# A change to a kernel

A Trainium2 kernel in raw Bass for eight cores. Each change is traced through the code before it is run; then its result is given, and at the end why.

## The inputs

From the reference program:

~~~python
kernel_name = 'mk_seq_postln_d1_jaxref_2048_e5bb43'
def setup_inputs(seed: int = 0):
    np.random.seed(seed)
    _w = jnp.asarray
    def _L0_attn_setup():
        import jax, jax.numpy as jnp
        import numpy as np
        H, KVH, DH = (16, 4, 128)
        EPS = 1e-08
        def _rmsnorm(t, gamma):
            ms = jnp.mean(t * t, axis=-1, keepdims=True)
            return t * jax.lax.rsqrt(ms + EPS) * gamma
        key = jax.random.key(seed)
        ks = jax.random.split(key, 5)
        d = H * DH
        kv_d = KVH * DH
        x = jax.random.normal(ks[0], (2, 2048, d), dtype=jnp.float32)
        Wq = jax.random.normal(ks[1], (d, d), dtype=jnp.float32) * d ** (-0.5)
        Wk = jax.random.normal(ks[2], (d, kv_d), dtype=jnp.float32) * d ** (-0.5)
        Wv = jax.random.normal(ks[3], (d, kv_d), dtype=jnp.float32) * d ** (-0.5)
        Wo = jax.random.normal(ks[4], (d, d), dtype=jnp.float32) * d ** (-0.5)
        q_gamma = jnp.ones((DH,), dtype=jnp.float32)
        k_gamma = jnp.ones((DH,), dtype=jnp.float32)
        return {'x': x, 'Wq': Wq, 'Wk': Wk, 'Wv': Wv, 'Wo': Wo, 'q_gamma': q_gamma, 'k_gamma': k_gamma}
    _L0_attn_in = _L0_attn_setup()
    def _L0_ffn_setup():
        import jax, jax.numpy as jnp
        import numpy as np
        DIM_IN = 2048
        DIM_HIDDEN = 8192
        key = jax.random.key(seed)
        k_x, k_g, k_u, k_d = jax.random.split(key, 4)
        s_in = 1.0 / np.sqrt(DIM_IN)
        s_hid = 1.0 / np.sqrt(DIM_HIDDEN)
        x = jax.random.normal(k_x, (4, 2048, DIM_IN), dtype=jnp.float32)
        w_gate = jax.random.uniform(k_g, (DIM_HIDDEN, DIM_IN), jnp.float32, -s_in, s_in)
        w_up = jax.random.uniform(k_u, (DIM_HIDDEN, DIM_IN), jnp.float32, -s_in, s_in)
        w_down = jax.random.uniform(k_d, (DIM_IN, DIM_HIDDEN), jnp.float32, -s_hid, s_hid)
        return {'x': x, 'w_gate': w_gate, 'w_up': w_up, 'w_down': w_down}
    _L0_ffn_in = _L0_ffn_setup()
    _d = {
        "L0_attn_x": _L0_attn_in["x"],
        "L0_attn_Wq": _L0_attn_in["Wq"],
        "L0_attn_Wk": _L0_attn_in["Wk"],
        "L0_attn_Wv": _L0_attn_in["Wv"],
        "L0_attn_Wo": _L0_attn_in["Wo"],
        "L0_attn_q_gamma": _L0_attn_in["q_gamma"],
        "L0_attn_k_gamma": _L0_attn_in["k_gamma"],
        "L0_ffn_w_gate": _L0_ffn_in["w_gate"],
        "L0_ffn_w_up": _L0_ffn_in["w_up"],
        "L0_ffn_w_down": _L0_ffn_in["w_down"],
    }
    _x0 = _d["L0_attn_x"]
    _d["L0_attn_x"] = jax.random.normal(jax.random.fold_in(jax.random.key(seed), 1), (2, 4096, 2048), dtype=_x0.dtype)
    del _x0
    return _d
~~~

## The kernel

This version passes the check below.

~~~python
import numpy as np
from contextlib import ExitStack
import concourse.bass as bass
import concourse.mybir as mybir
from concourse.bass_utils import run_bass_kernel_spmd
F32 = mybir.dt.float32
F16 = mybir.dt.float16
BF16 = mybir.dt.bfloat16
AX = mybir.AxisListType.X
OP = mybir.AluOpType
ACT = mybir.ActivationFunctionType
B, S, D = 2, 4096, 2048
H, KVH, DH = 16, 4, 128
HID = 8192
NT = 8
NKT = S // 128
NH = NT * H
EPS_RMS = 1e-8
EPS_LN = 1e-5
BIG = 3.0e38
PRING = 12288
TRING = 16384
def item(i):
    hg, s = i // 32, i // 4 % 8
    return hg, s, 7 - s, 4 * hg + i % 4
CH = []
NCH = []
for _i in range(NH):
    _nb = item(_i)[2] + 1
    _kb, _c = 0, 0
    while _kb < _nb:
        _w = 1 if (_nb - _kb) % 2 else 2
        CH.append((_i, _c, _kb, _w))
        _kb += _w
        _c += 1
    NCH.append(_c)
NC = len(CH)
LASTC = [max(n for n in range(NC) if CH[n][0] == i) for i in range(NH)]
MORE = [sum(NCH[j] > 2 for j in range(i + 1)) for i in range(NH)]
PTC = [sum(NCH[j] for j in range(i % 4, i + 1, 4)) for i in range(NH)]
MANY = [sum(NCH[j] > 1 for j in range(i + 1)) for i in range(NH)]
QN = 384
QD = []
_blk = 0
for _n in range(NC):
    _blk += CH[_n][3]
    _prev = QD[-1] if QD else 0
    QD.append(min(QN, int(QN * _blk / (576 * 0.96)), _prev // 16 * 16 + 16))
TM = []
for _n in range(NC):
    _q = QD[_n] - (QD[_n - 1] if _n else 0)
    _w = CH[_n][3]
    TM.append((TM[-1] if TM else 0.0) + (_w * 0.432 + 0.884 * _q if QD[_n] < QN else _w * 0.9))
def upto(times):
    return [sum(t <= TM[n] for t in times) for n in range(NC)]
def span(table, n):
    return range(table[n - 1] if n else 0, table[n])
def when_q(m):
    return TM[min(n for n in range(NC) if QD[n] >= m)]
TEND = [TM[LASTC[i]] for i in range(NH)]
NORM = upto([t + 4.0 for t in TEND])
PV0 = [0]
PVT = []
for _p in range(NH // 2):
    _k = 4 * (item(2 * _p)[2] + 1)
    _len = TEND[2 * _p + 1] - (TEND[2 * _p - 1] if _p else 0.0)
    for _j in range(_k):
        _t = TEND[2 * _p + 1] + (18.0 if _p < 52 else 13.0) + 0.6 * _len * _j / _k
        PVT.append(max(_t, PVT[-1] + (1.5 if _j == 0 else 0.0) if PVT else 0.0))
    PV0.append(PV0[-1] + _k)
VD = upto(PVT)
ZEV = [sum(PV0[p + 1] <= v for p in range(NH // 2)) for v in VD]
QEV = upto([when_q(16 * (u + 1)) for u in range(24)])
XLD = upto([when_q(16 * (u + 1)) + 0.3 for u in range(24)])
_qn = []
for _u in range(24):
    for _j in range(6):
        _qn.append(max(when_q(16 * (_u + 1)) + 5.0 + 1.2 * _j, _qn[-1] if _qn else 0.0))
QNORM = upto(_qn)
QSQ = upto([when_q(16 * (u + 1)) + 2.5 for u in range(24)])
QTR = upto([_qn[6 * u + 5] + 1.0 for u in range(24)])
WPLACE = [0, 1, 2, 3, 4, 0, 1, 2, 3, 5, 6, 4, 0, 1, 2, 3]
WNTH = [WPLACE[:k + 1].count(WPLACE[k]) for k in range(16)]
WFREE = {11: 29, 12: 30, 13: 31, 14: 32, 15: 61}
WQL = upto([60.0, TEND[31] + 20.0, TEND[31] + 50.0, when_q(4 * WFREE[11]) + 0.3,
            TEND[63] + 20.0, TEND[63] + 45.0, TEND[63] + 70.0, when_q(4 * WFREE[15]) + 0.3])
_t3 = TEND[95]
WOL = upto([_t3 + 16.0 + 12.0 * k for k in range(8)])
WOC = upto([_t3 + 16.0 + 12.0 * (k // 4) + 9.0 + 0.8 * (k % 4) for k in range(32)])
FLD = upto([when_q(QN) + 0.3 + 8.0 * k for k in range(5)])
def ring(sizes, cap):
    offs, olds, cur = [], [], 0
    for k, w in enumerate(sizes):
        if cur + w > cap:
            cur = 0
        old = [j for j in range(max(0, k - 40), k)
               if offs[j] < cur + w and cur < offs[j] + sizes[j]]
        live = []
        for j in old:
            if not any(offs[m] < offs[j] + sizes[j] and offs[j] < offs[m] + sizes[m]
                       and offs[m] <= max(offs[j], cur) and
                       offs[m] + sizes[m] >= min(offs[j] + sizes[j], cur + w)
                       for m in range(j + 1, k)):
                live.append(j)
        offs.append(cur)
        olds.append(live)
        cur += w
    return offs, olds
POFF, POLD = ring([512 * (item(i)[2] + 1) for i in range(NH)], PRING)
TOFF, TOLD = ring([1024 * (item(2 * p)[2] + 1) for p in range(NH // 2)], TRING)
def build_program():
    nc = bass.Bass("TRN2", target_bir_lowering=False,
                   dynamic_dma_scratch_size=2048)
    def inp(name, shape):
        return nc.dram_tensor(name, shape, F32, kind="ExternalInput").ap()
    xkv_d = inp("xkv", [8, 4, 128, 4, 512])
    xa_d = inp("xa", [8, 128, 2, 1024])
    xt_d = inp("xt", [NT, 128, 16, 128])
    xq_d = inp("xq", [NT, 128, D])
    wq_d = inp("wq", [16, 128, 4, 512])
    wkv_d = inp("wkv", [8, 128, 2, 1024])
    wo_d = inp("wo", [2, 8, 128, 2, 1024])
    wg_d = inp("wg", [64, 128, 16, 128])
    wu_d = inp("wu", [64, 128, 16, 128])
    wd_d = inp("wd", [64, 128, 4, 512])
    gq_d = inp("gq", [128, DH])
    gk_d = inp("gk", [128, DH])
    mask_d = inp("mask", [128, 512])
    eye_d = nc.inline_tensor(np.eye(128, dtype=np.float32), "eye").ap()
    out_d = nc.dram_tensor("out", [NT * 128, D], F32, kind="ExternalOutput").ap()
    TE, VE, SE, SY, GP = nc.tensor, nc.vector, nc.scalar, nc.sync, nc.gpsimd
    AT_C = 2176
    AT_QZ = AT_C + 3072
    AT_KV = AT_QZ + 32768
    AT_WQ = AT_KV + 65536
    AT_P = AT_WQ + 40960
    AT_XT = AT_P + 24576
    AT_PT = AT_XT + 16384
    AT_EX = AT_PT + 32768
    def at(name, shape, dtype, offset):
        return nc.alloc_sbuf_tensor_at(name, shape, dtype, offset=offset)
    gq = at("gq_s", [128, DH], F32, AT_C)
    gk = at("gk_s", [128, DH], F32, AT_C + 512)
    half = at("half", [128, 4], F32, AT_C + 1024)
    one = at("one", [128, 4], F32, AT_C + 1056)
    mx = at("mx", [128, 8, 4], F32, AT_C + 1088)
    el = at("el", [128, 8, 4], F32, AT_C + 1216)
    ww = at("ww", [128, 8, 4], F32, AT_C + 1344)
    jw = at("jw", [128, 8, 4], F32, AT_C + 1472)
    mm = at("mm", [128, 8], F32, AT_C + 1600)
    ll = at("ll", [128, 8], F32, AT_C + 1632)
    rl = at("rl", [128, 8], F32, AT_C + 1664)
    qs = at("qs", [128, 2, 4], F32, AT_C + 1696)
    qe = at("qe", [128, 2, 4], F32, AT_C + 1728)
    qr = at("qr", [128, 2, 4], F32, AT_C + 1760)
    ks = at("ks", [128, 2, 4], F32, AT_C + 2304)
    ke = at("ke", [128, 2, 4], F32, AT_C + 2336)
    kr = at("kr", [128, 2, 4], F32, AT_C + 2368)
    sa = at("sa", [128, 8, 2], F32, AT_C + 2400)
    sm = at("sm", [128, 8], F32, AT_C + 2464)
    nm = at("nm", [128, 8], F32, AT_C + 2496)
    sv = at("sv", [128, 8], F32, AT_C + 2528)
    se = at("se", [128, 8], F32, AT_C + 2560)
    rs = at("rs", [128, 8], F32, AT_C + 2592)
    sb = at("sb", [128, 8, 4], F32, AT_C + 2624)
    sc = at("sc", [128, 8, 2], F32, AT_C + 2752)
    qz = at("qz", [128, H, 1024], F16, AT_QZ)
    kv = at("kv", [128, KVH, 8192], F16, AT_KV)
    wqr = [at(f"wqr{i}", [128, 4, 512], F32, AT_WQ + 8192 * i if i < 5 else
              AT_KV + 8192 * (i - 5)) for i in range(7)]
    mask32 = at("mask32", [128, 512], F32, AT_EX)
    mask = at("mask_s", [128, 512], BF16, AT_EX + 2048)
    idm32 = at("idm32", [128, 128], F32, AT_EX + 3072)
    idm = at("idm", [128, 128], BF16, AT_EX + 3584)
    q16 = [at(f"q16_{i}", [128, 512], F16, AT_EX + 8192 + 1024 * i) for i in range(2)]
    def sem(name):
        return nc.alloc_semaphore(name)
    d_gam = sem("d_gam")
    d_mask = sem("d_mask")
    s_mask = sem("s_mask")
    s_one = sem("s_one")
    s_half = sem("s_half")
    s_gneg = sem("s_gneg")
    d_wq = [sem(f"d_wq{i}") for i in range(7)]
    d_qt = [sem(f"d_qt{i}") for i in range(2)]
    d_kt = [sem(f"d_kt{i}") for i in range(2)]
    d_xt = [sem(f"d_xt{i}") for i in range(2)]
    s_vev = sem("s_vev")
    s_qn = sem("s_qn")
    s_qsq = sem("s_qsq")
    s_qeps = sem("s_qeps")
    s_qr = sem("s_qr")
    s_qsc = sem("s_qsc")
    def square_q(u, src):
        p = u % 2
        if u >= 2:
            SE.wait_ge(d_qt[p], 16 * (u // 2))
            SE.wait_ge(s_qeps, u - 1)
        for j in range(4):
            sq = SE.activation(q16[p][:, 128 * j:128 * (j + 1)],
                               src[:, 128 * j:128 * (j + 1)], ACT.Square,
                               accum_out=qs[:, p, j:j + 1])
        sq.then_inc(s_qsq, 1)
    def normalise_q(j, u, src):
        p = u % 2
        if j == 0:
            GP.wait_ge(s_qsq, u + 1)
            GP.tensor_scalar(qe[:, p, :], qs[:, p, :], 1.0, DH * EPS_RMS,
                             OP.mult, OP.add).then_inc(s_qeps, 1)
            GP.wait_ge(s_qeps, u + 1)
            GP.tensor_tensor(qr[:, p, :], qe[:, p, :], half[:], op=OP.pow).then_inc(s_qr, 1)
        elif j < 5:
            if j == 1:
                GP.wait_ge(s_qr, u + 1)
            h = j - 1
            GP.tensor_scalar(src[:, 128 * h:128 * (h + 1)], src[:, 128 * h:128 * (h + 1)],
                             qr[:, p, h:h + 1], None, OP.mult).then_inc(s_qsc, 1)
        else:
            GP.wait_ge(s_qsc, 4 * u + 4)
            GP.tensor_tensor(q16[p][:].rearrange("p (a b) -> p a b", a=4),
                             src[:].rearrange("p (a b) -> p a b", a=4),
                             gq[:].unsqueeze(1).broadcast_to([128, 4, DH]),
                             op=OP.mult).then_inc(s_qn, 1)
    def transpose_q(u, hg, s):
        SY.wait_ge(s_qn, u + 1)
        SY.dma_start_transpose(qz[:, 4 * hg:4 * hg + 4, 128 * s:128 * (s + 1)],
                               q16[u % 2][:]).then_inc(d_qt[u % 2], 16)
    xs = [at(f"xs{i}", [128, 2, 1024], F32, (AT_XT if i < 2 else AT_P) + 8192 * (i % 2))
          for i in range(4)]
    x16 = [at(f"x16_{i}", [128, 16, 512], F16, AT_XT if i == 0 else AT_P) for i in range(2)]
    wkv = at("wkv_s", [128, 16, 1024], F16, AT_PT)
    stg = [at(f"stg{i}", [128, 2048], F32, AT_QZ + 8192 + 8192 * i) for i in range(3)]
    q32a = [at(f"q32a{i}", [128, 512], F32,
               (AT_WQ + 3 * 8192 if i < 4 else AT_P + 16384) + 2048 * (i % 4)) for i in range(8)]
    sqk = at("sqk", [128, 512], F32, AT_EX + 4096)
    k16 = [at(f"k16_{i}", [128, 512], F16, AT_EX + 6144 + 1024 * i) for i in range(2)]
    psa = nc.psum_tensor("psa", [128, 8, 512], F32)
    pa = psa.__enter__()
    d_a0 = [sem(f"d_a0_{i}") for i in range(2)]
    d_xa = [sem(f"d_xa{i}") for i in range(4)]
    d_stg = [sem(f"d_stg{i}") for i in range(3)]
    s_wkvc = sem("s_wkvc")
    s_xc = sem("s_xc")
    s_qa = sem("s_qa")
    s_qaev = sem("s_qaev")
    s_qaes = sem("s_qaes")
    s_kvmm = sem("s_kvmm")
    s_ksq = sem("s_ksq")
    s_kred = sem("s_kred")
    s_keps = sem("s_keps")
    s_kr = sem("s_kr")
    s_kn = sem("s_kn")
    def load_stage(m):
        if m >= 3:
            k = m - 3
            if k < 8:
                SE.wait_ge(s_wkvc, k + 1)
            else:
                SE.wait_ge(s_xc, k - 7)
        if m < 8:
            SE.dma_start(stg[m % 3][:], wkv_d[m].rearrange("p a b -> p (a b)")
                         ).then_inc(d_stg[m % 3], 16)
        else:
            SE.dma_start(stg[m % 3][:],
                         xkv_d[(m - 8) // 4, (m - 8) % 4].rearrange("p a b -> p (a b)")
                         ).then_inc(d_stg[m % 3], 16)
    def cast_x(k):
        kb, c = k // 4, k % 4
        VE.wait_ge(d_stg[(k + 8) % 3], 16 * ((k + 8) // 3 + 1))
        if kb < 2 and c == 0:
            VE.wait_ge(s_qa, 6 if kb == 0 else 8)
        if kb >= 2 and c == 0:
            VE.wait_ge(s_kvmm, 4 * (kb - 1))
        VE.tensor_copy(x16[kb % 2][:, 4 * c:4 * c + 4, :],
                       stg[(k + 8) % 3][:]).then_inc(s_xc, 1)
    def front_sync():
        for dc in range(2):
            SY.dma_start(wqr[0][:, dc, :], wq_d[0, :, dc, :]).then_inc(d_a0[dc], 16)
            SY.dma_start(xs[0][:, dc, :], xa_d[0, :, dc, :]).then_inc(d_a0[dc], 16)
        SY.dma_start(wqr[0][:, 2:4, :], wq_d[0, :, 2:4, :]).then_inc(d_wq[0], 16)
        SY.dma_start(xs[1][:], xa_d[1]).then_inc(d_xa[1], 16)
        SY.dma_start(gq[:], gq_d).then_inc(d_gam, 16)
        SY.dma_start(gk[:], gk_d).then_inc(d_gam, 16)
        for b in range(2, 8):
            if b % 2 == 0:
                SY.dma_start(wqr[b // 2][:], wq_d[b // 2]).then_inc(d_wq[b // 2], 16)
            if b >= 4:
                SY.wait_ge(s_qa, b - 3)
            SY.dma_start(xs[b % 4][:], xa_d[b]).then_inc(d_xa[b % 4], 16)
        SY.dma_start(mask32[:], mask_d).then_inc(d_mask, 16)
        SY.dma_start(idm32[:], eye_d).then_inc(d_mask, 16)
        for kt in range(NKT):
            SY.wait_ge(s_kn, kt + 1)
            SY.dma_start_transpose(kv[:, :, 128 * kt:128 * (kt + 1)],
                                   k16[kt % 2][:]).then_inc(d_kt[kt % 2], 16)
            if kt < 8:
                transpose_q(kt, 0, kt)
    def front_scalar():
        SE.wait_ge(d_a0[1], 32)
        for m in range(3):
            load_stage(m)
        for m in range(8):
            SE.wait_ge(d_stg[m % 3], 16 * (m // 3 + 1))
            SE.copy(wkv[:, 2 * m:2 * m + 2, :], stg[m % 3][:]).then_inc(s_wkvc, 1)
            load_stage(m + 3)
        for m in range(11, 15):
            load_stage(m)
        SE.wait_ge(s_qa, 8)
        for j in range(4, 8):
            cp = SE.copy(q32a[j][:], pa[:, j, :])
        cp.then_inc(s_qaes, 1)
        for kt in range(NKT):
            SE.wait_ge(s_kvmm, kt + 1)
            if kt >= 1:
                SE.wait_ge(s_kred, kt)
            SE.activation(sqk[:], pa[:, 2 * (kt % 4), :], ACT.Square).then_inc(s_ksq, 1)
            SE.copy(kv[:, :, 4096 + 128 * kt:4096 + 128 * (kt + 1)],
                    pa[:, 2 * (kt % 4) + 1, :]).then_inc(s_vev, 1)
            if kt < 8:
                if kt == 0:
                    SE.wait_ge(s_qaev, 1)
                if kt == 4:
                    SE.wait_ge(s_qaes, 1)
                square_q(kt, q32a[kt])
            if 15 + kt < 40:
                load_stage(15 + kt)
            if 6 <= kt < 10:
                SE.dma_start(wqr[WPLACE[kt - 2]][:], wq_d[kt - 2]
                             ).then_inc(d_wq[WPLACE[kt - 2]], 16)
            if kt in (28, 29):
                SE.dma_start(xt[kt - 28][:], xt_d[kt - 28]).then_inc(d_xt[kt - 28], 16)
    def front_vector():
        VE.memset(half[:], -0.5).then_inc(s_half, 1)
        VE.memset(one[:], -1.0).then_inc(s_one, 1)
        VE.wait_ge(d_gam, 32)
        VE.tensor_scalar(gq[:], gq[:], -1.0, None, op0=OP.mult).then_inc(s_gneg, 1)
        for k in range(4):
            cast_x(k)
        VE.wait_ge(d_mask, 32)
        VE.tensor_copy(mask[:], mask32[:])
        VE.tensor_copy(idm[:], idm32[:]).then_inc(s_mask, 1)
        VE.wait_ge(s_qa, 8)
        for j in range(4):
            cp = VE.tensor_copy(q32a[j][:], pa[:, j, :])
        cp.then_inc(s_qaev, 1)
        for kt in range(NKT):
            if 4 + kt < 32:
                cast_x(4 + kt)
            p = kt % 2
            VE.wait_ge(s_ksq, kt + 1)
            VE.tensor_reduce(ks[:, p, :], sqk[:].rearrange("p (a b) -> p a b", a=4),
                             axis=AX, op=OP.add).then_inc(s_kred, 1)
            VE.wait_ge(s_kr, kt + 1)
            if kt >= 2:
                VE.wait_ge(d_kt[p], 16 * (kt // 2))
            for h in range(4):
                ap = VE.scalar_tensor_tensor(k16[p][:, 128 * h:128 * (h + 1)],
                                             pa[:, 2 * (kt % 4), 128 * h:128 * (h + 1)],
                                             kr[:, p, h:h + 1], gk[:],
                                             op0=OP.mult, op1=OP.mult)
            ap.then_inc(s_kn, 1)
    def front_gpsimd():
        GP.wait_ge(s_half, 1)
        GP.wait_ge(s_one, 1)
        GP.wait_ge(s_gneg, 1)
        for kt in range(NKT):
            p = kt % 2
            GP.wait_ge(s_kred, kt + 1)
            GP.tensor_scalar(ke[:, p, :], ks[:, p, :], 1.0 / DH, EPS_RMS,
                             OP.mult, OP.add).then_inc(s_keps, 1)
            GP.wait_ge(s_keps, kt + 1)
            GP.tensor_tensor(kr[:, p, :], ke[:, p, :], half[:], op=OP.pow).then_inc(s_kr, 1)
            if kt < 8:
                for j in range(6):
                    normalise_q(j, kt, q32a[kt])
    def front_tensor():
        for dc in range(16):
            b = dc // 2
            if dc < 2:
                TE.wait_ge(d_a0[dc], 32)
            if dc == 2:
                TE.wait_ge(d_wq[0], 16)
            if dc >= 4 and dc % 4 == 0:
                TE.wait_ge(d_wq[dc // 4], 16)
            if dc >= 2 and dc % 2 == 0:
                TE.wait_ge(d_xa[b % 4], 16 * (b // 4 + (0 if b == 4 else 1)))
            for s in range(NT):
                mq = TE.matmul(pa[:, s, :], xs[b % 4][:, dc % 2, 128 * s:128 * (s + 1)],
                               wqr[dc // 4][:, dc % 4, :], start=(dc == 0), stop=(dc == 15))
            if dc % 2 == 1:
                mq.then_inc(s_qa, 1)
        for kt in range(NKT):
            kb, j, o = kt // 4, kt % 4, 2 * (kt % 4)
            if j == 0:
                TE.wait_ge(s_xc, 4 * (kb + 1))
            if kt == 0:
                TE.wait_ge(s_wkvc, 8)
                TE.wait_ge(s_qaev, 1)
            if kt == 2:
                TE.wait_ge(s_qaes, 1)
            if kt >= 4:
                TE.wait_ge(s_kn, kt - 3)
                TE.wait_ge(s_vev, kt - 3)
            for dc in range(16):
                TE.matmul(pa[:, o, :], x16[kb % 2][:, dc, 128 * j:128 * (j + 1)],
                          wkv[:, dc, 0:512], start=(dc == 0), stop=(dc == 15))
                mk = TE.matmul(pa[:, o + 1, :], x16[kb % 2][:, dc, 128 * j:128 * (j + 1)],
                               wkv[:, dc, 512:1024], start=(dc == 0), stop=(dc == 15))
            mk.then_inc(s_kvmm, 1)
    xt = [at(f"xt{i}", [128, 16, 128], F32, AT_XT + 8192 * i) for i in range(2)]
    front_sync()
    front_scalar()
    front_vector()
    front_gpsimd()
    front_tensor()
    psa.__exit__(None, None, None)
    pr = at("pr", [128, PRING], F16, AT_P)
    pt = at("pt", [128, TRING], F16, AT_PT)
    q32 = [at(f"q32_{i}", [128, 512], F32, AT_EX + 4096 + 2048 * i) for i in range(2)]
    f = at("f", [128, NT, D], F32, AT_WQ)
    woa = at("woa", [128, 16, 1024], F16, AT_KV)
    wob = at("wob", [128, 16, 1024], F16, AT_KV + 32768)
    wst = [at(f"wst{i}", [128, 2048], F32, AT_KV + 32768 + 8192 * i) for i in range(2)]
    ctx_c = ExitStack()
    pss = [ctx_c.enter_context(nc.psum_tensor(f"pss{i}", [128, 1024], F32)) for i in range(3)]
    psv = ctx_c.enter_context(nc.psum_tensor("psv", [128, 512], F32))
    psq = ctx_c.enter_context(nc.psum_tensor("psq", [128, 512], F32))
    d_pt = [sem(f"d_pt{i}") for i in range(4)]
    d_wst = [sem(f"d_wst{i}") for i in range(2)]
    d_f = [sem(f"d_f{i}") for i in range(8)]
    s_sc = sem("s_sc")
    s_min = sem("s_min")
    s_mm = sem("s_mm")
    s_exp = sem("s_exp")
    s_ww = sem("s_ww")
    s_ll = sem("s_ll")
    s_jw = sem("s_jw")
    s_jv = sem("s_jv")
    s_rl = sem("s_rl")
    s_nrm = sem("s_nrm")
    s_pv = sem("s_pv")
    s_zev = sem("s_zev")
    s_qb = sem("s_qb")
    s_qe = sem("s_qe")
    s_woa = sem("s_woa")
    def q_matmul(m):
        u, dc = m // 16, m % 16
        idx = 4 * (1 + u // 8) + dc // 4
        if dc == 0:
            TE.wait_ge(d_xt[u % 2], 16 * (u // 2 + 1))
            if u > 0:
                TE.wait_ge(s_qe, u)
        if dc % 4 == 0 and u % 8 == 0:
            TE.wait_ge(d_wq[WPLACE[idx]], 16 * WNTH[idx])
        mq = TE.matmul(psq[:], xt[u % 2][:, dc, :], wqr[WPLACE[idx]][:, dc % 4, :],
                       start=(dc == 0), stop=(dc == 15))
        if dc % 4 == 3:
            mq.then_inc(s_qb, 1)
    def v_matmul(v):
        p = max(q for q in range(NH // 2) if PV0[q] <= v)
        kt = v - PV0[p]
        hg, s, g, _ = item(2 * p)
        if kt == 0:
            TE.wait_ge(d_pt[2 * p % 4], 16 * PTC[2 * p])
            TE.wait_ge(d_pt[(2 * p + 1) % 4], 16 * PTC[2 * p + 1])
            if p > 0:
                TE.wait_ge(s_zev, p)
            else:
                TE.wait_ge(s_vev, NKT)
        mv = TE.matmul(psv[:, 0:256], kv[:, hg, 4096 + 128 * kt:4096 + 128 * (kt + 1)],
                       pt[:, TOFF[p] + 256 * kt:TOFF[p] + 256 * (kt + 1)],
                       start=(kt == 0), stop=(kt == 4 * g + 3))
        if kt == 4 * g + 3:
            mv.then_inc(s_pv, 1)
    def joint_tensor():
        TE.wait_ge(s_kn, NKT)
        TE.wait_ge(s_vev, NKT)
        TE.wait_ge(s_mask, 1)
        for n in range(NC):
            i, c, kb, nb = CH[n]
            hg, s, g, h = item(i)
            if n >= 3:
                TE.wait_ge(s_exp, n - 2)
            if i == 0:
                TE.wait_ge(d_kt[0], 32 * (kb + nb))
                TE.wait_ge(d_kt[1], 32 * (kb + nb))
            if c == 0 and i % 4 == 0:
                TE.wait_ge(d_qt[i // 4 % 2], 16 * (i // 8 + 1))
            for j in range(nb):
                diagonal = kb + j == g
                ms = TE.matmul(pss[n % 3][:, 512 * j:512 * (j + 1)],
                               qz[:, h, 128 * s:128 * (s + 1)],
                               kv[:, hg, 512 * (kb + j):512 * (kb + j + 1)],
                               start=True, stop=not diagonal)
                if diagonal:
                    ms = TE.matmul(pss[n % 3][:, 512 * j:512 * (j + 1)], idm[:], mask[:],
                                   start=False, stop=True)
            ms.then_inc(s_sc, 1)
            for v in span(VD, n):
                v_matmul(v)
            for m in span(QD, n):
                q_matmul(m)
        for v in range(VD[-1], PV0[-1]):
            v_matmul(v)
    def normalise_p(i):
        g = item(i)[2]
        VE.wait_ge(s_rl, i + 1)
        o = POFF[i]
        for n in range(LASTC[i] - NCH[i] + 1, LASTC[i] + 1):
            _, c, kb, nb = CH[n]
            sl = pr[:, o + 512 * kb:o + 512 * (kb + nb)]
            if NCH[i] > 1:
                VE.tensor_scalar(sl, sl, ww[:, i % 8, c:c + 1], rl[:, i % 8:i % 8 + 1],
                                 op0=OP.mult, op1=OP.mult).then_inc(s_nrm, 1)
            else:
                VE.tensor_scalar(sl, sl, rl[:, i % 8:i % 8 + 1], None,
                                 op0=OP.mult).then_inc(s_nrm, 1)
    def values_out(p):
        hg, s, g, h = item(2 * p)
        SE.wait_ge(s_pv, p + 1)
        SE.copy(qz[:, h:h + 2, 128 * s:128 * (s + 1)], psv[:, 0:256]).then_inc(s_zev, 1)
    def joint_vector():
        for n in range(NC):
            i, c, kb, nb = CH[n]
            k = i % 8
            last = c == NCH[i] - 1
            VE.wait_ge(s_sc, n + 1)
            VE.tensor_reduce(mx[:, k, c:c + 1], pss[n % 3][:, 0:512 * nb],
                             axis=AX, op=OP.min).then_inc(s_min, 1)
            if last:
                if c > 0:
                    VE.wait_ge(s_min, n + 1)
                    VE.tensor_reduce(mm[:, k:k + 1], mx[:, k, 0:c + 1],
                                     axis=AX, op=OP.min).then_inc(s_mm, 1)
            for j in span(NORM, n):
                normalise_p(j)
        for j in range(NORM[-1], NH):
            normalise_p(j)
    def joint_scalar():
        for n in range(NC):
            i, c, kb, nb = CH[n]
            k = i % 8
            if c == 0:
                for j in POLD[i]:
                    SE.wait_ge(d_pt[j % 4], 16 * PTC[j])
            for p in span(ZEV, n):
                values_out(p)
            for u in span(QEV, n):
                SE.wait_ge(s_qb, 4 * (u + 1))
                if u >= 2:
                    SE.wait_ge(s_qn, 8 + u - 1)
                SE.copy(q32[u % 2][:], psq[:]).then_inc(s_qe, 1)
            SE.wait_ge(s_min, n + 1)
            SE.activation(pr[:, POFF[i] + 512 * kb:POFF[i] + 512 * (kb + nb)],
                          pss[n % 3][:, 0:512 * nb], ACT.Exp, bias=mx[:, k, c:c + 1],
                          scale=-1.0, accum_out=el[:, k, c:c + 1]).then_inc(s_exp, 1)
            if c > 0 and c == NCH[i] - 1:
                SE.wait_ge(s_mm, MANY[i])
                SE.activation(ww[:, k, 0:c + 1], mx[:, k, 0:c + 1], ACT.Exp,
                              bias=mm[:, k:k + 1], scale=-1.0).then_inc(s_ww, 1)
            for u in span(QSQ, n):
                SE.wait_ge(s_qe, u + 1)
                square_q(8 + u, q32[u % 2])
            for u in span(XLD, n):
                if u + 2 < 24:
                    SE.dma_start(xt[u % 2][:], xt_d[(u + 2) % 8]).then_inc(d_xt[u % 2], 16)
            for w in span(WQL, n):
                idx = 8 + w
                if idx == 10:
                    SE.wait_ge(s_pv, 16)
                if idx > 10:
                    SE.wait_ge(s_qb, WFREE[idx])
                SE.dma_start(wqr[WPLACE[idx]][:], wq_d[idx]).then_inc(d_wq[WPLACE[idx]], 16)
            for w in span(WOL, n):
                if w >= 2:
                    SE.wait_ge(s_woa, 4 * (w - 1))
                if w == 1:
                    SE.wait_ge(s_pv, 48)
                SE.dma_start(wst[w % 2][:], wo_d[0, w].rearrange("p a b -> p (a b)")
                             ).then_inc(d_wst[w % 2], 16)
            for s in span(FLD, n):
                if s == 0:
                    SE.wait_ge(s_qb, 96)
                SE.dma_start(f[:, s, :], xq_d[s]).then_inc(d_f[s], 16)
        for s in range(FLD[-1], 5):
            SE.dma_start(f[:, s, :], xq_d[s]).then_inc(d_f[s], 16)
        for p in range(ZEV[-1], NH // 2):
            values_out(p)
    def joint_gpsimd():
        for n in range(NC):
            i, c, kb, nb = CH[n]
            k = i % 8
            if c == NCH[i] - 1:
                if c > 0:
                    GP.wait_ge(s_ww, MANY[i])
                    GP.tensor_tensor(jw[:, k, 0:c + 1], ww[:, k, 0:c + 1], el[:, k, 0:c + 1],
                                     op=OP.mult).then_inc(s_jw, 1)
                    GP.wait_ge(s_jw, MANY[i])
                    if c == 3:
                        GP.tensor_tensor(jw[:, k, 0:2], jw[:, k, 0:2], jw[:, k, 2:4],
                                         op=OP.add).then_inc(s_jv, 1)
                    if c == 2:
                        GP.tensor_tensor(jw[:, k, 0:1], jw[:, k, 0:1], jw[:, k, 2:3],
                                         op=OP.add).then_inc(s_jv, 1)
                    if c >= 2:
                        GP.wait_ge(s_jv, MORE[i])
                    GP.tensor_tensor(ll[:, k:k + 1], jw[:, k, 0:1], jw[:, k, 1:2],
                                     op=OP.add).then_inc(s_ll, 1)
                    GP.wait_ge(s_ll, MANY[i])
                    GP.tensor_tensor(rl[:, k:k + 1], ll[:, k:k + 1], one[:, 0:1],
                                     op=OP.pow).then_inc(s_rl, 1)
                else:
                    GP.wait_ge(s_exp, n + 1)
                    GP.tensor_tensor(rl[:, k:k + 1], el[:, k, 0:1], one[:, 0:1],
                                     op=OP.pow).then_inc(s_rl, 1)
            for m in span(QNORM, n):
                normalise_q(m % 6, 8 + m // 6, q32[m // 6 % 2])
            for m in span(WOC, n):
                w, j = m // 4, m % 4
                if j == 0:
                    GP.wait_ge(d_wst[w % 2], 16 * (w // 2 + 1))
                GP.tensor_copy(woa[:, 2 * w + j // 2, 512 * (j % 2):512 * (j % 2 + 1)],
                               wst[w % 2][:, 512 * j:512 * (j + 1)]).then_inc(s_woa, 1)
    def transpose_p(i):
        p = i // 2
        g = item(i)[2]
        if i % 2 == 0 and TOLD[p]:
            SY.wait_ge(s_pv, max(TOLD[p]) + 1)
        if i >= 4:
            SY.wait_ge(d_pt[i % 4], 16 * PTC[i - 4])
        dst = pt[:, TOFF[p]:TOFF[p] + 1024 * (g + 1)].rearrange(
            "p (k h q) -> p k h q", h=2, q=128)
        for n in range(LASTC[i] - NCH[i] + 1, LASTC[i] + 1):
            _, c, kb, nb = CH[n]
            SY.wait_ge(s_nrm, n + 1)
            SY.dma_start_transpose(dst[:, 4 * kb:4 * (kb + nb), i % 2, :],
                                   pr[:, POFF[i] + 512 * kb:POFF[i] + 512 * (kb + nb)]
                                   ).then_inc(d_pt[i % 4], 16)
    def joint_sync():
        SY.wait_ge(s_vev, NKT)
        for n in range(NC):
            for i in span(NORM, n):
                transpose_p(i)
            for u in span(QTR, n):
                transpose_q(8 + u, 1 + u // 8, u % 8)
        for i in range(NORM[-1], NH):
            transpose_p(i)
    joint_sync()
    joint_scalar()
    joint_vector()
    joint_gpsimd()
    joint_tensor()
    ctx_c.close()
    yT = at("yT", [128, 16, 1024], F16, AT_PT)
    ost = [at(f"ost{i}", [128, 2048], F32, AT_PT + 8192 * i) for i in range(4)]
    y16 = [at(f"y16_{i}", [128, D], F16, AT_EX + 4096 * i) for i in range(2)]
    fst = [at(f"fst{i}", [128, 2048], F32, AT_KV + 8192 * i) for i in range(4)]
    wg16 = [at(f"wg16_{i}", [128, 16, 128], F16, AT_XT + 8192 * i) for i in range(2)]
    wu16 = [at(f"wu16_{i}", [128, 16, 128], F16, AT_XT + 8192 * i + 4096) for i in range(2)]
    ctx_d = ExitStack()
    pso = [ctx_d.enter_context(nc.psum_tensor(f"pso{i}", [128, 1024], F32)) for i in range(4)]
    d_ost = [sem(f"d_ost{i}") for i in range(4)]
    d_yt = [sem(f"d_yt{i}") for i in range(2)]
    d_fst = [sem(f"d_fst{i}") for i in range(4)]
    s_wob = sem("s_wob")
    s_o = sem("s_o")
    s_or = sem("s_or")
    s_sum = sem("s_sum")
    s_nm = sem("s_nm")
    s_var = sem("s_var")
    s_veps = sem("s_veps")
    s_rs = sem("s_rs")
    s_y = sem("s_y")
    s_y16 = sem("s_y16")
    s_wc = sem("s_wc")
    s_wdc = sem("s_wdc")
    def place_gu(n, up):
        return (2 * n if n < 2 else 3 * n - 1) + up
    def place_d(q):
        return 3 * q + 4 if q < 62 else 190 + q - 62
    ORDER = {}
    for _m in range(64):
        ORDER[place_gu(_m, 0)] = (wg_d, _m)
        ORDER[place_gu(_m, 1)] = (wu_d, _m)
        ORDER[place_d(_m)] = (wd_d, _m)
    def load_ffn(k):
        if k >= 4:
            kind, m = ORDER[k - 4]
            if kind is wd_d:
                SY.wait_ge(s_wdc, m + 1)
            else:
                SY.wait_ge(s_wc, 2 * m + (2 if kind is wu_d else 1))
        kind, m = ORDER[k]
        SY.dma_start(fst[k % 4][:], kind[m].rearrange("p a b -> p (a b)")
                     ).then_inc(d_fst[k % 4], 16)
    def cast_gu(n):
        if n >= 2:
            SE.wait_ge(s_up, n - 1)
        for up in range(2):
            k = place_gu(n, up)
            SE.wait_ge(d_fst[k % 4], 16 * (k // 4 + 1))
            SE.copy((wu16 if up else wg16)[n % 2][:], fst[k % 4][:]).then_inc(s_wc, 1)
    def out_sync():
        SY.wait_ge(s_pv, 64)
        for b in range(4):
            SY.dma_start(ost[b][:], wo_d[1, b].rearrange("p a b -> p (a b)")
                         ).then_inc(d_ost[b], 16)
        for j in range(4):
            SY.wait_ge(d_pt[j], 16 * PTC[NH - 4 + j])
        for s in range(5, 8):
            SY.dma_start(f[:, s, :], xq_d[s]).then_inc(d_f[s], 16)
        for b in range(4, 8):
            SY.wait_ge(s_wob, b - 3)
            SY.dma_start(ost[b % 4][:], wo_d[1, b].rearrange("p a b -> p (a b)")
                         ).then_inc(d_ost[b % 4], 16)
        SY.wait_ge(s_o, 8)
        for k in range(4):
            load_ffn(k)
        SY.wait_ge(s_wob, 8)
        for s in range(NT):
            SY.wait_ge(s_y16, s + 1)
            SY.dma_start_transpose(yT[:, :, 128 * s:128 * (s + 1)],
                                   y16[s % 2][:]).then_inc(d_yt[s % 2], 16)
            if s >= 4:
                load_ffn(s)
    def out_tensor():
        TE.wait_ge(s_woa, 32)
        for s in range(NT):
            TE.wait_ge(s_zev, 2 * (24 + s) + 2)
            if s == 0:
                TE.wait_ge(s_exp, NC)
            if s == 3:
                TE.wait_ge(s_zev, 64)
            if s >= 4:
                TE.wait_ge(s_or, s - 3)
            for h in range(H):
                for j in range(2):
                    mo = TE.matmul(pso[s % 4][:, 512 * j:512 * (j + 1)],
                                   qz[:, h, 128 * s:128 * (s + 1)],
                                   woa[:, h, 512 * j:512 * (j + 1)],
                                   start=(h == 0), stop=(h == H - 1))
            mo.then_inc(s_o, 1)
        TE.wait_ge(s_wob, 8)
        for s in range(NT):
            TE.wait_ge(s_or, 8 + s - 3)
            for h in range(H):
                for j in range(2):
                    mo = TE.matmul(pso[s % 4][:, 512 * j:512 * (j + 1)],
                                   qz[:, h, 128 * s:128 * (s + 1)],
                                   wob[:, h, 512 * j:512 * (j + 1)],
                                   start=(h == 0), stop=(h == H - 1))
            mo.then_inc(s_o, 1)
    def out_vector():
        for a in range(2):
            for s in range(NT):
                sl = f[:, s, 1024 * a:1024 * (a + 1)]
                VE.wait_ge(s_o, 8 * a + s + 1)
                if a == 0:
                    VE.wait_ge(d_f[s], 16)
                VE.scalar_tensor_tensor(sl, sl, 2.0, pso[s % 4][:], op0=OP.mult, op1=OP.add,
                                        accum_out=sa[:, s, a:a + 1]).then_inc(s_or, 1)
                if a == 1:
                    VE.wait_ge(s_rs, s + 1)
                    VE.tensor_scalar(f[:, s, :], f[:, s, :], nm[:, s:s + 1], rs[:, s:s + 1],
                                     op0=OP.add, op1=OP.mult).then_inc(s_y, 1)
    def out_gpsimd():
        for s in range(NT):
            GP.wait_ge(s_or, 8 + s + 1)
            GP.tensor_tensor(sm[:, s:s + 1], sa[:, s, 0:1], sa[:, s, 1:2],
                             op=OP.add).then_inc(s_sum, 1)
            GP.wait_ge(s_sum, s + 1)
            GP.tensor_scalar(nm[:, s:s + 1], sm[:, s:s + 1], -1.0 / D, 0.0,
                             OP.mult, OP.add).then_inc(s_nm, 1)
            GP.wait_ge(s_var, s + 1)
            GP.tensor_scalar(se[:, s:s + 1], sv[:, s:s + 1], 1.0 / D, EPS_LN,
                             OP.mult, OP.add).then_inc(s_veps, 1)
            GP.wait_ge(s_veps, s + 1)
            GP.tensor_tensor(rs[:, s:s + 1], se[:, s:s + 1], half[:, 0:1],
                             op=OP.pow).then_inc(s_rs, 1)
    def out_scalar():
        SE.wait_ge(s_pv, 64)
        for b in range(8):
            SE.wait_ge(d_ost[b % 4], 16 * (b // 4 + 1))
            SE.copy(wob[:, 2 * b:2 * b + 2, :], ost[b % 4][:]).then_inc(s_wob, 1)
        for s in range(NT):
            SE.wait_ge(s_nm, s + 1)
            if s >= 2:
                SE.wait_ge(d_yt[s % 2], 16 * (s // 2))
            SE.activation(y16[s % 2][:], f[:, s, :], ACT.Square, bias=nm[:, s:s + 1],
                          accum_out=sv[:, s:s + 1]).then_inc(s_var, 1)
            if s in (2, 4):
                cast_gu((s - 2) // 2)
            SE.wait_ge(s_y, s + 1)
            SE.copy(y16[s % 2][:], f[:, s, :]).then_inc(s_y16, 1)
    s_up = sem("s_up")
    out_sync()
    out_scalar()
    out_vector()
    out_gpsimd()
    out_tensor()
    ctx_d.close()
    gated = at("gated", [128, 16, 1024], F16, AT_QZ)
    wd16 = [at(f"wd16_{i}", [128, 8, 512], F16, AT_KV + 32768 + 8192 * i if i < 4 else AT_EX)
            for i in range(5)]
    gsil = at("gsil", [128, 1024], F16, AT_EX + 8192)
    jf = at("jf", [128, D], F32, AT_XT)
    ctx_e = ExitStack()
    psg = [ctx_e.enter_context(nc.psum_tensor("psg0", [128, 1024], F32))]
    psu = [ctx_e.enter_context(nc.psum_tensor("psu0", [128, 1024], F32))]
    psg.append(ctx_e.enter_context(nc.psum_tensor("psg1", [128, 1024], F32)))
    psu.append(ctx_e.enter_context(nc.psum_tensor("psu1", [128, 1024], F32)))
    d_out = [sem(f"d_out{i}") for i in range(2)]
    s_gate = sem("s_gate")
    s_silu = sem("s_silu")
    s_mult = sem("s_mult")
    s_down = sem("s_down")
    s_facc = sem("s_facc")
    s_fsum = sem("s_fsum")
    s_fsm = sem("s_fsm")
    s_fnm = sem("s_fnm")
    s_fvar = sem("s_fvar")
    s_feps = sem("s_feps")
    s_frs = sem("s_frs")
    s_fo = sem("s_fo")
    def banks(n):
        return n % 2 if n < 8 else 0
    def psd(m):
        return (psg if m % 4 < 2 else psu)[1][:, 512 * (m % 2):512 * (m % 2 + 1)]
    def ffn_sync():
        for k in range(8, 192):
            load_ffn(k)
        for t in range(NT):
            SY.wait_ge(s_fo, t + 1)
            SY.dma_start(out_d[128 * (7 - t):128 * (8 - t), :], f[:, t, :]
                         ).then_inc(d_out[t % 2], 16)
        SY.wait_ge(d_out[0], 64)
        SY.wait_ge(d_out[1], 64)
    def ffn_scalar():
        for n in range(64):
            if 2 <= n + 1 < 64:
                cast_gu(n + 1)
            SE.wait_ge(s_gate, n + 1)
            if n > 0:
                SE.wait_ge(s_mult, n)
            SE.activation(gsil[:], psg[banks(n)][:], ACT.Silu).then_inc(s_silu, 1)
        SE.wait_ge(s_up, 64)
        for t in range(NT):
            SE.wait_ge(s_fnm, t + 1)
            SE.activation(jf[:], f[:, t, :], ACT.Square, bias=nm[:, t:t + 1],
                          accum_out=sv[:, t:t + 1]).then_inc(s_fvar, 1)
    def project(ps, w16, n, a):
        for dc in range(16):
            mp = TE.matmul(ps[:, 512 * a:512 * (a + 1)], w16[n % 2][:, dc, :],
                           yT[:, dc, 512 * a:512 * (a + 1)], start=(dc == 0), stop=(dc == 15))
        return mp
    def down(m, e, d, t):
        if m >= 4:
            TE.wait_ge(s_facc, m - 3)
        for j in range(8):
            md = TE.matmul(psd(m), gated[:, (8 * e + j) % 16, 128 * t:128 * (t + 1)],
                           wd16[(4 * e + d) % 5][:, j, :], start=(j == 0), stop=(j == 7))
        md.then_inc(s_down, 1)
    def ffn_tensor():
        TE.wait_ge(s_or, 16)
        TE.wait_ge(d_yt[0], 32)
        TE.wait_ge(d_yt[1], 32)
        TE.wait_ge(s_wc, 2)
        project(psg[0], wg16, 0, 0)
        project(psu[0], wu16, 0, 0)
        TE.wait_ge(s_wc, 4)
        project(psg[1], wg16, 1, 0)
        project(psu[1], wu16, 1, 0)
        TE.wait_ge(d_yt[0], 64)
        TE.wait_ge(d_yt[1], 64)
        project(psg[0], wg16, 0, 1).then_inc(s_gate, 1)
        project(psu[0], wu16, 0, 1).then_inc(s_up, 1)
        project(psg[1], wg16, 1, 1).then_inc(s_gate, 1)
        project(psu[1], wu16, 1, 1).then_inc(s_up, 1)
        for n in range(2, 64):
            p = banks(n)
            prev = n - 2 if n <= 8 else n - 1
            TE.wait_ge(s_wc, 2 * n + 2)
            TE.wait_ge(s_silu, prev + 1)
            project(psg[p], wg16, n, 0)
            project(psg[p], wg16, n, 1).then_inc(s_gate, 1)
            TE.wait_ge(s_mult, prev + 1)
            project(psu[p], wu16, n, 0)
            project(psu[p], wu16, n, 1).then_inc(s_up, 1)
            if n >= 8:
                e, d = n // 8 - 1, n % 8 // 2
                TE.wait_ge(s_mult, 8 * e + 8)
                TE.wait_ge(s_wdc, 2 * (4 * e + d) + 2)
                for t in range(4):
                    down(4 * (n - 8) + t, e, d, 4 * (n % 2) + t)
        TE.wait_ge(s_mult, 64)
        TE.wait_ge(s_wdc, 64)
        for t in range(NT):
            for d in range(4):
                down(224 + 4 * t + d, 7, d, t)
    def cast_d(q):
        k, blk = place_d(q), q // 2
        VE.wait_ge(d_fst[k % 4], 16 * (k // 4 + 1))
        if blk == 4 and q % 2 == 0:
            VE.wait_ge(d_yt[0], 64)
            VE.wait_ge(d_yt[1], 64)
        VE.tensor_copy(wd16[blk % 5][:, 4 * (q % 2):4 * (q % 2) + 4, :],
                       fst[k % 4][:]).then_inc(s_wdc, 1)
    def ffn_vector():
        VE.wait_ge(s_o, 16)
        for n in range(64):
            cast_d(n)
            VE.wait_ge(s_silu, n + 1)
            VE.wait_ge(s_up, n + 1)
            VE.tensor_mul(gated[:, n % 16, :], gsil[:], psu[banks(n)][:]).then_inc(s_mult, 1)
            if n >= 8:
                d = n % 8 // 2
                for t in range(4):
                    m = 4 * (n - 8) + t
                    sl = f[:, 4 * (n % 2) + t, 512 * d:512 * (d + 1)]
                    VE.wait_ge(s_down, m + 1)
                    VE.tensor_add(sl, sl, psd(m)).then_inc(s_facc, 1)
        for t in range(NT):
            for d in range(4):
                m = 224 + 4 * t + d
                sl = f[:, t, 512 * d:512 * (d + 1)]
                VE.wait_ge(s_down, m + 1)
                VE.scalar_tensor_tensor(sl, sl, 1.0, psd(m), op0=OP.mult, op1=OP.add,
                                        accum_out=sb[:, t, d:d + 1]).then_inc(s_facc, 1)
                if d == 2 and t > 0:
                    last_norm(t - 1)
        last_norm(NT - 1)
    def last_norm(t):
        VE.wait_ge(s_frs, t + 1)
        VE.tensor_scalar(f[:, t, :], f[:, t, :], nm[:, t:t + 1], rs[:, t:t + 1],
                         op0=OP.add, op1=OP.mult).then_inc(s_fo, 1)
    def ffn_gpsimd():
        for t in range(NT):
            GP.wait_ge(s_facc, 224 + 4 * t + 4)
            GP.tensor_tensor(sc[:, t, :], sb[:, t, 0:2], sb[:, t, 2:4],
                             op=OP.add).then_inc(s_fsum, 1)
            GP.wait_ge(s_fsum, t + 1)
            GP.tensor_tensor(sm[:, t:t + 1], sc[:, t, 0:1], sc[:, t, 1:2],
                             op=OP.add).then_inc(s_fsm, 1)
            GP.wait_ge(s_fsm, t + 1)
            GP.tensor_scalar(nm[:, t:t + 1], sm[:, t:t + 1], -1.0 / D, 0.0,
                             OP.mult, OP.add).then_inc(s_fnm, 1)
            GP.wait_ge(s_fvar, t + 1)
            GP.tensor_scalar(se[:, t:t + 1], sv[:, t:t + 1], 1.0 / D, EPS_LN,
                             OP.mult, OP.add).then_inc(s_feps, 1)
            GP.wait_ge(s_feps, t + 1)
            GP.tensor_tensor(rs[:, t:t + 1], se[:, t:t + 1], half[:, 0:1],
                             op=OP.pow).then_inc(s_frs, 1)
    ffn_sync()
    ffn_scalar()
    ffn_vector()
    ffn_gpsimd()
    ffn_tensor()
    ctx_e.close()
    return nc
def kernel(L0_attn_x, L0_attn_Wq, L0_attn_Wk, L0_attn_Wv, L0_attn_Wo,
           L0_attn_q_gamma, L0_attn_k_gamma,
           L0_ffn_w_gate, L0_ffn_w_up, L0_ffn_w_down):
    def arr(a):
        return np.asarray(a, dtype=np.float32)
    def lay(a, shape, order):
        return np.ascontiguousarray(a.reshape(shape).transpose(order))
    x = arr(L0_attn_x)
    wq = lay(arr(L0_attn_Wq), (4, 4, 128, 4, 512), (3, 0, 2, 1, 4)).reshape(16, 128, 4, 512)
    wkv = np.concatenate([arr(L0_attn_Wk), arr(L0_attn_Wv)], axis=1)
    wkv = lay(wkv, (8, 2, 128, 1024), (0, 2, 1, 3))
    wo = lay(arr(L0_attn_Wo), (8, 2, 128, 2, 1024), (3, 0, 2, 1, 4))
    wg = lay(arr(L0_ffn_w_gate), (64, 128, 16, 128), (0, 3, 2, 1))
    wu = lay(arr(L0_ffn_w_up), (64, 128, 16, 128), (0, 3, 2, 1))
    wd = lay(arr(L0_ffn_w_down), (4, 512, 8, 2, 4, 128), (2, 0, 3, 5, 4, 1)
             ).reshape(64, 128, 4, 512)
    gq = np.ascontiguousarray(np.broadcast_to(arr(L0_attn_q_gamma), (128, DH)))
    gk = np.ascontiguousarray(np.broadcast_to(arr(L0_attn_k_gamma), (128, DH)))
    xkv = [lay(x[b], (8, 512, 4, 4, 128), (0, 2, 4, 3, 1)) for b in range(B)]
    in_maps = []
    metas = []
    for c in range(8):
        b = c % 2
        tpos = [4 * (7 - s) + c // 2 for s in range(NT)]
        rows = np.stack([x[b][128 * t:128 * (t + 1)] for t in tpos])
        xa = lay(rows, (1024, 8, 2, 128), (1, 3, 2, 0))
        xt = lay(rows, (NT, 128, 16, 128), (0, 3, 2, 1))
        mask = np.where(np.arange(512)[None, :] <= 128 * (c // 2) + np.arange(128)[:, None],
                        0.0, BIG).astype(np.float32)
        in_maps.append({
            "xkv": xkv[b], "xa": xa, "xt": xt, "xq": rows,
            "wq": wq, "wkv": wkv, "wo": wo, "wg": wg, "wu": wu, "wd": wd,
            "gq": gq, "gk": gk, "mask": mask,
        })
        metas.append((b, tpos))
    nc = build_program()
    res = run_bass_kernel_spmd(nc, in_maps, core_ids=list(range(8)))
    out = np.empty((B, S, D), dtype=np.float32)
    for c in range(8):
        b, tpos = metas[c]
        o = res.results[c]["out"]
        for s in range(NT):
            t = tpos[s]
            out[b, 128 * t:128 * (t + 1), :] = o[128 * (7 - s):128 * (8 - s), :]
    return out
~~~

## The check

Each version is built for the chip and then run in the instruction-level simulator with its race detector on. The run must end, and the outputs must be finite and agree with the reference within bounds. A version can fail by a data race, a semaphore race, a deadlock, NaN or inf, wrong values, a read of memory that it has not written, or a refusal by the build. The simulator fills memory that was never written with NaN and refuses most reads of bytes that still belong to an earlier tile. The race detector takes semaphore waits and drains, with what follows from them, as order. Queue order serves between TensorE's matmuls and transposes, except in the row-tile case below; on another engine it does not order a compute instruction's write after an earlier compute instruction's read, whatever the distance. It also counts as data races, when nothing orders them, two engines on one PSUM bank and 32-partition quadrant, reads included; two matmuls from different row tiles of one tiling mode into one bank and quadrant; and two Pool instructions in which different Q7 cores both read or both write the same 16 partitions, the cores being counted from each operand's start partition. A wait on an engine's compute instruction covers its earlier compute instructions. Most reads of SBUF or PSUM bytes last written under another tensor's name are refused, padding included.

## Change 1, to the kernel above

~~~diff
--- before.py
+++ after.py
@@ -69,7 +69,7 @@
         PVT.append(max(_t, PVT[-1] + (1.5 if _j == 0 else 0.0) if PVT else 0.0))
     PV0.append(PV0[-1] + _k)
 VD = upto(PVT)
-ZEV = [sum(PV0[p + 1] <= v for p in range(NH // 2)) for v in VD]
+ZEV = [0] + [sum(PV0[p + 1] <= v for p in range(NH // 2)) for v in VD[:-1]]
 QEV = upto([when_q(16 * (u + 1)) for u in range(24)])
 XLD = upto([when_q(16 * (u + 1)) + 0.3 for u in range(24)])
 _qn = []
@@ -463,11 +463,9 @@
         if kt == 0:
             TE.wait_ge(d_pt[2 * p % 4], 16 * PTC[2 * p])
             TE.wait_ge(d_pt[(2 * p + 1) % 4], 16 * PTC[2 * p + 1])
-            if p > 0:
-                TE.wait_ge(s_zev, p)
-            else:
-                TE.wait_ge(s_vev, NKT)
-        mv = TE.matmul(psv[:, 0:256], kv[:, hg, 4096 + 128 * kt:4096 + 128 * (kt + 1)],
+            if p > 1:
+                TE.wait_ge(s_zev, p - 1)
+        mv = TE.matmul(psv[:, 256 * (p % 2):256 * (p % 2) + 256], kv[:, hg, 4096 + 128 * kt:4096 + 128 * (kt + 1)],
                        pt[:, TOFF[p] + 256 * kt:TOFF[p] + 256 * (kt + 1)],
                        start=(kt == 0), stop=(kt == 4 * g + 3))
         if kt == 4 * g + 3:
@@ -518,7 +516,8 @@
     def values_out(p):
         hg, s, g, h = item(2 * p)
         SE.wait_ge(s_pv, p + 1)
-        SE.copy(qz[:, h:h + 2, 128 * s:128 * (s + 1)], psv[:, 0:256]).then_inc(s_zev, 1)
+        SE.copy(qz[:, h:h + 2, 128 * s:128 * (s + 1)],
+                psv[:, 256 * (p % 2):256 * (p % 2) + 256]).then_inc(s_zev, 1)
     def joint_vector():
         for n in range(NC):
             i, c, kb, nb = CH[n]
@@ -540,11 +539,11 @@
         for n in range(NC):
             i, c, kb, nb = CH[n]
             k = i % 8
+            for p in span(ZEV, n):
+                values_out(p)
             if c == 0:
                 for j in POLD[i]:
                     SE.wait_ge(d_pt[j % 4], 16 * PTC[j])
-            for p in span(ZEV, n):
-                values_out(p)
             for u in span(QEV, n):
                 SE.wait_ge(s_qb, 4 * (u + 1))
                 if u >= 2:
~~~

### Trace

1. Hunks in order.
- `ZEV = [0] + [... for v in VD[:-1]]`: the static chunk at which ScalarE emits each `values_out` moves one chunk later; the length stays NC.
- `v_matmul`: the wait `s_zev >= p` for p > 0 becomes `s_zev >= p - 1` for p > 1; the p = 0 wait on `s_vev` goes; the output becomes `psv[:, 256*(p%2) : +256]`.
- `values_out`: reads the same half, `256*(p%2)`.
- `joint_scalar`: the `values_out` span moves ahead of the `POLD` wait on `d_pt`.

2. Schedule shift. Before, with pair p's last value matmul in TE chunk n, `values_out(p)` stood in ScalarE chunk n. Now it stands in chunk n+1, before `exp(n+1)`. Entry 0 is 0, so `span(ZEV, 0)` is empty. The tail `range(ZEV[-1], NH // 2)` picks up everything through p = 63, so each of the 64 copies is emitted once. `s_zev` still ends at 64, which is what `TE.wait_ge(s_zev, 64)` at s == 3 in `out_tensor` needs. Counts close.

3. The removed `s_vev` wait for p = 0. `joint_tensor` opens with `TE.wait_ge(s_kn, NKT)` and `TE.wait_ge(s_vev, NKT)`, ahead of every `v_matmul` on the same queue. V data in `kv` and the older readers of the bank under `pa` are covered. Closed by those two lines.

4. Legality and written bytes. `psv` is `[128, 512]` F32, 2048 bytes per partition: one full bank. Pair 1 writes columns 256..511, inside it. `values_out(1)` reads columns 256..511 after `s_pv >= 2`, which the last matmul of pair 1 raises. An ACT copy from PSUM to F16 in SBUF was legal and stays so. Nothing unwritten is read.

5. Accumulation bits. Does `start` of pair p spoil pair p-1 in the other half? The Trainium skill's PSUM page says that a first matmul clears written bits over the whole bank but leaves the data. Pair p-1 has issued its last accumulating matmul before pair p starts, and matmuls complete in program order. The sums in the other half survive. Closed.

6. Deadlock. Can TE chunk n wait for a copy that ScalarE reaches only after waiting on TE chunk n? `QEV` in ScalarE chunk n waits on `s_qb` from q matmuls, which follow the value matmuls of TE chunk n. A value matmul of pair p there needs `values_out(p-2)`. `PVT` puts at least 1.5 before the first matmul of each pair, so p starts at least 3.0 after the end of p-2. A chunk while Q work remains takes about 2 * 0.432 + 0.884 * 2 = 2.63 at most, so p-2 ended in TE chunk n-1 or earlier and its copy stands at ScalarE chunk n or earlier, before `QEV`. In the last chunks the tail copies wait only on `s_pv`. No cycle there.

7. The `POLD` move. `values_out` now waits for `s_pv` from TE chunk n-1 before the `d_pt` wait. Those value matmuls need `d_pt` of items whose exps ended some 13 to 18 time units earlier, so they do not need the later exp behind `POLD`. Taking the copy first helps the `s_pv` that `transpose_p` waits for through `TOLD`. Closed.

8. The bank. Both halves of `psv` lie in one 2 KiB bank, and every access covers partitions 0..127, thus the same four quadrants. TE writes for pair p and the ScalarE read for pair p-1 now use different columns of that bank. Is there an order between them? The new direct wait is `s_zev >= p - 1`; the increments numbered 1..p-1 come from `values_out(0)` to `values_out(p-2)`. So `values_out(p-1)` is not covered. Before, `s_zev >= p` covered it. The Trainium skill's PSUM page says that a TensorE write and a ScalarE read in one bank and quadrant collide even on disjoint columns.

9. Could another wait supply the order? TE at chunk m does `TE.wait_ge(s_exp, m - 2)`, covering exp(m-3) and earlier ScalarE work. With pair p-1 ending in TE chunk n, its copy sits before exp(n+1), so TE is ordered after it only from chunk n+4. Pair p must start at n+4 or later for this to close. For pairs 2q with g = 5 after g = 6: the earlier pair holds 14 blocks and the later 12, so the gap is about 12 - 0.6 * 14 = 3.6 blocks, roughly two chunks. That is under four. For g = 0 pairs there are only two chunks per pair. Between g = 7 pairs 0 and 1 (8 chunks each) the gap is about 0.4 * 8 = 3.2 chunks, borderline.

10. Other waits of TE: `d_pt` for items 2p and 2p+1 leads back through `s_nrm` and `s_rl` to exps of those items, which precede the copy of p-1 in ScalarE's queue by many chunks at small g. `s_qe` and `d_xt` occur only when a new Q unit starts, every 16 q matmuls, and cannot serve each pair.

11. The tail is the sharpest case. The last pairs start at `TEND + 13.0`, and with Q work finished a g = 0 pair lasts about 1.8, so several last pairs fall in `for v in range(VD[-1], PV0[-1])`, after all `s_exp` waits. For p = 63 the waits are `d_pt` of items 126 and 127 and `s_zev >= 62`, covering `values_out(61)`. `values_out(62)` waits only `s_pv >= 63`, raised by the matmul immediately before pair 63. Both accesses become free to run together: a ScalarE read of columns 0..255 against a TE write of columns 256..511 in one bank.

12. The bank's next owner. `pso[3]` takes this space, and `s_zev >= 64` at s == 3 covers all copies. No further fault.

13. Forecast. Counts, bits, SBUF reuse and progress close. The half-bank double buffer removes the direct wait separating the copy of pair p-1 from the matmuls of pair p, and the detector counts that pairing on one bank and quadrant as a data race. It appears among the first small-g pairs at the latest and certainly in the tail. Expected first failure: a PSUM bank conflict on `psv`.

Verdict before the run: it fails with a data race (chance of passing: 3 in 100).

### Result

The version failed with a data race.

~~~text
PsumBankConflict: PSUM bank conflict (core 0): Activation READ(psv) and the earlier PE WRITE(psv) both use PSUM bank 6, partitions 0-31, and nothing orders them: the earlier instruction is PE instruction #1336 and engine Activation is only synchronized with PE instructions through #1324.
Prior Instruction I-7363 :  PE Matmult out=[dt.float32@psv_set:[[512, 128], [1, 256]]] in=[dt.float16@pt_2277_set+1024:[[16384, 128], [1, 256]], dt.float16@kv_69_set+4608:[[32768, 128], [1, 128]]] start_tensor_calc=False stop_tensor_calc=False tile_size=(128, 128) tile_position=(0, 0) 
Current Instruction I-3271 : ACT TensorCopy out=[dt.float16@qz_68_set+2048:[[16384, 128], [1024, 2], [1, 128]]] in=[dt.float32@psv_set+256:[[512, 128], [1, 256]]]  update:S[s_zev]++1
~~~

## Why change 1 failed

Another version passed the same check. Against the failing version (the hunks that bear on the fault; 7 others are left out):

~~~diff
--- before.py
+++ after.py
@@ -463,20 +468,26 @@
         if kt == 0:
             TE.wait_ge(d_pt[2 * p % 4], 16 * PTC[2 * p])
             TE.wait_ge(d_pt[(2 * p + 1) % 4], 16 * PTC[2 * p + 1])
-            if p > 1:
-                TE.wait_ge(s_zev, p - 1)
-        mv = TE.matmul(psv[:, 256 * (p % 2):256 * (p % 2) + 256], kv[:, hg, 4096 + 128 * kt:4096 + 128 * (kt + 1)],
+            if p > 0:
+                TE.wait_ge(s_zev, p)
+            else:
+                TE.wait_ge(s_vev, NKT)
+        mv = TE.matmul(psv[:, 0:256], kv[:, hg, 4096 + 128 * kt:4096 + 128 * (kt + 1)],
                        pt[:, TOFF[p] + 256 * kt:TOFF[p] + 256 * (kt + 1)],
                        start=(kt == 0), stop=(kt == 4 * g + 3))
         if kt == 4 * g + 3:
             mv.then_inc(s_pv, 1)
     def joint_tensor():
-        TE.wait_ge(s_kn, NKT)
-        TE.wait_ge(s_vev, NKT)
         TE.wait_ge(s_mask, 1)
         for n in range(NC):
             i, c, kb, nb = CH[n]
             hg, s, g, h = item(i)
+            if n < 3:
+                TE.wait_ge(s_kn, NKT - 3 + n)
+                TE.wait_ge(s_vev, NKT - 3 + n)
+            if n == 3:
+                TE.wait_ge(s_kn, NKT)
+                TE.wait_ge(s_vev, NKT)
             if n >= 3:
                 TE.wait_ge(s_exp, n - 2)
             if i == 0:
@@ -516,8 +527,7 @@
     def values_out(p):
         hg, s, g, h = item(2 * p)
         SE.wait_ge(s_pv, p + 1)
-        SE.copy(qz[:, h:h + 2, 128 * s:128 * (s + 1)],
-                psv[:, 256 * (p % 2):256 * (p % 2) + 256]).then_inc(s_zev, 1)
+        SE.copy(qz[:, h:h + 2, 128 * s:128 * (s + 1)], psv[:, 0:256]).then_inc(s_zev, 1)
     def joint_vector():
         for n in range(NC):
             i, c, kb, nb = CH[n]
~~~

The rule comes from the message and the Trainium skill's PSUM page: a TensorE write and a ScalarE read in one bank and 32-partition quadrant must be ordered, even on disjoint columns.

The three `pss` tensors take banks 0 to 5, so `psv` is bank 6. Its two halves, `256 * (p % 2)`, share that bank. The printed offsets identify the pair. The ACT output `qz_68_set+2048` is head 2, slot 0, and its input starts at column 256: this is `values_out(1)`. The PE write reads `pt` at 1024 and V at 4608, so it is `kt` 4 of a pair with `TOFF` 0, writing column 0. Pair 2 fits, since two 8192-element pairs fill `TRING` and its own offset wraps to 0.

Pair 2's only `s_zev` wait is `TE.wait_ge(s_zev, p - 1)`, which asks for 1 and covers `values_out(0)`. The copy waits `s_pv >= 2`, likely PE #1324, the end of pair 1. Nothing orders it against #1336.

In the passing kernel `TE.wait_ge(s_zev, p)` protected this. The repair restores that wait and one half, `psv[:, 0:256]`. The wait is the cure; it orders the accesses rather than hiding them.

On a chip the same overlap raises `PSUM_COLLISION`, and the colliding read mostly returns wrong data, so harm follows whenever the two coincide (not run).

The trace in hindsight. The forecast was right. Step 8 decided it: `s_zev >= p - 1` leaves `values_out(p-1)` uncovered while both halves share one bank. Steps 9 to 11 looked for another ordering wait and found none that serves every pair. Recounted: exp(n+1) is covered from TE chunk n+4; a chunk with Q work is at most 2 * 0.432 + 0.884 * 2 = 2.632 long, under the 3.0 between pairs p-2 and p; a g = 0 pair has two chunks.

The result settles where it shows first: pair 2 (g = 6) after pair 1 (g = 7), with about 14 - 0.6 * 16 = 4.4 blocks between them, earlier than the tail that step 11 called sharpest. Step 9's chunk gaps were estimates. Bank 6 agrees with step 12's placement under `pso[3]`.

To carry over. When a PSUM buffer is split into halves for double buffering and its reuse wait is loosened by one, check whether both halves lie in one bank. If they do and their accesses share a 32-partition quadrant, the reader of one half still needs an order with the TensorE writes to the other.
